# A change to a kernel

A Trainium2 kernel in raw Bass. Each change is traced through the code before it is run; then its result is given, and at the end why.

## The inputs

From the reference program:

~~~python
kernel_name = 'mk_adaln_ffn_d2_seqx_r4_a27a66'
~~~

The reference program's inputs, by name, type and shape:

~~~text
x: float32 [32, 64, 1024]
cond_128: float32 [32, 128]
fside_S_0: float32 [64]
L0_cond_weight: float32 [64, 16, 9]
L0_cond_c_weight: float32 [64, 128]
L0_ffn_w_up_codes: int32 [2818048]
L0_ffn_w_up_absmax: float32 [44032]
L0_ffn_b_up: float32 [2752]
L0_ffn_w_up_lora_a: float32 [1024, 16]
L0_ffn_w_up_lora_b: float32 [16, 2752]
L0_ffn_w_down_codes: int32 [2818048]
L0_ffn_w_down_absmax: float32 [44032]
L0_ffn_b_down: float32 [1024]
L0_ffn_w_down_lora_a: float32 [2752, 16]
L0_ffn_w_down_lora_b: float32 [16, 1024]
L1_cond_W0: float32 [128, 128]
L1_cond_b0: float32 [128]
L1_cond_W1: float32 [128, 128]
L1_cond_b1: float32 [128]
L1_cond_W2: float32 [128, 8]
L1_cond_b2: float32 [8]
L1_cond_weight: float32 [8, 64, 64, 1]
L1_cond_bias_k: float32 [8, 64]
L1_ffn_gate_w: float32 [8, 1024]
L1_ffn_gate_b: float32 [8]
L1_ffn_expert_w: float32 [8, 1024, 1024]
L1_ffn_expert_b: float32 [8, 1024]
~~~

## The kernel

This version passes the check below. Parts that the changes do not touch are left out, as marked.

~~~python
from contextlib import ExitStack
import concourse.bass as bass
import numpy as np
from concourse import mybir
F32 = mybir.dt.float32
F32R = mybir.dt.float32r
BF16 = mybir.dt.bfloat16
I32 = mybir.dt.int32
U32 = mybir.dt.uint32
ALU = mybir.AluOpType
ACT = mybir.ActivationFunctionType
AX = mybir.AxisListType
P = 128
B, CH, L = 32, 64, 1024
GROUPS, TAPS = 4, 9
GC = CH // GROUPS
J = P // GC
MB = L // J + 1
# ... lines 19 to 22 left out
CHUNK = 512
NC = N // CHUNK
CB = CHUNK // CH
JOBS = NC * UNITS
WT = 4 * UNITS
KT = L // P
R = 16
RS = 32
RK = 3 * RS
E = 8
# ... lines 33 to 39 stand in the diff
NS = (N + E * (ST - 1)) // ST
NSP = NS + 1
SC = NS * ST // P
ONEHOT = 5
EMPTY = 1 << 20
NF4 = np.array([-1.0, -0.6961928009986877, -0.5250730514526367, -0.39491748809814453, -0.28444138169288635,
                -0.18477343022823334, -0.09105003625154495, 0.0, 0.07958029955625534, 0.16093020141124725,
                0.24611230194568634, 0.33791524171829224, 0.44070982933044434, 0.5626170039176941,
                0.7229568362236023, 1.0], np.float32)
def nf4_terms():
    f, terms = NF4.astype(np.float64), []
# ... lines 51 to 61 left out
def wait(eng, sem, value):
    if isinstance(value, int) and value <= 0:
        return
    eng.wait_ge(sem, value)
# ... lines 66 to 71 left out
def program(nc, x_nat, x_conv, toep, cond_t, ctx_w_t, chan_bias, codes_up, codes_dn, am_up, am_dn, bias_up,
            lora_tab, lora_up_b, lora_dn_at, bias_dn, w0, b0, w1, b1, w2, b2, kern, kern_b, gate_t, gate_b, gate_pick,
            exp_w, exp_b, out):
    TERMS = nf4_terms()
    NCH = len(TERMS) - 1
    ctx = ExitStack()
    with ctx:
        def sem(name):
            return ctx.enter_context(nc.semaphore(name))
        def sb(stack, name, shape, dt=F32):
            return stack.enter_context(nc.sbuf_tensor(name, shape, dt))
# ... lines 83 to 87 left out
        ones = sb(ctx, "ones", [P, P])
# ... lines 89 to 94 left out
        conv = ExitStack()
# ... lines 96 to 110 left out
        low = ExitStack()
        wl = sb(low, "wl", [P, 2, 4, L], F32R)
        low.close()
        sb(conv, "even_whole", [P, 4, L])
        stage0 = sb(conv, "stage0", [P, KT, 2, CHUNK], F32R)
        conv.close()
        sb(conv, "even_whole_too", [P, 4, L])
        tz1 = sb(conv, "tz1", [P, 2, GROUPS, P])
        ctxd1 = sb(conv, "ctxd1", [P, B - LATE, CH], F32R)
        late_xcv = [sb(conv, f"late_xcv{i}", [P, 2, GROUPS, MB]) for i in range(1, 4)]
        conv.close()
        tail = ExitStack()
        sb(tail, "last_low", [P, 4, L])
        kerns = sb(tail, "kerns", [E, CH * CH])
        aggs = sb(tail, "aggs", [P, 2 * 512])
# ... lines 126 to 131 stand in the diff
        z32 = sb(dyn, "z32", [P, 2, L])
        bdg = sb(dyn, "bdg", [P, TILES, P])
        gts = sb(dyn, "gts", [P, KT, GQ])
        zt = sb(dyn, "zt", [P, L])
        lt = sb(dyn, "lt", [P, 2, P])
        dyn.close()
        term = sb(late, "term", [P, 2, L])
        codes = sb(late, "codes", [P, 2, L], I32)
# ... lines 140 to 160 left out
        xcv = ((xcv0, *early_xcv), (xcv0, *late_xcv))
        tz, ctxd = (tz0, tz1), (ctxd0, ctxd1)
        stages = (stage0, stage1, stage2, ring)
# ... lines 164 to 174 left out
        before = sb(moe, "before", [P, E, E])
# ... lines 176 to 205 left out
        through = sb(moe, "through", [P, E], I32)
# ... lines 207 to 211 left out
        pair = [ctx.enter_context(nc.psum_tensor(f"pair{i}", [P, 1024], F32)) for i in range(4)]
        bank = [pair[i // 2][:, i % 2 * 512:(i % 2 + 1) * 512] for i in range(8)]
        ident_ready, ones_ready = sem("ident_ready"), sem("ones_ready")
        mlp_const, kerns_in, ffn_const = sem("mlp_const"), sem("kerns_in"), sem("ffn_const")
        mlp_mm, mlp_act, mlp_dve, att_ready = sem("mlp_mm"), sem("mlp_act"), sem("mlp_dve"), sem("att_ready")
        agg_mm, agg_ready, aggs_stored, bdg_zero = sem("agg_mm"), sem("agg_ready"), sem("aggs_stored"), sem("bdg_zero")
        aggb_mm, aggb_ready = sem("aggb_mm"), sem("aggb_ready")
        ctx_const, ctx_mm, ctx_split, mask_ready, ctxd_ready, tz_in = (sem(n) for n in (
            "ctx_const", "ctx_mm", "ctx_split", "mask_ready", "ctxd_ready", "tz_in"))
        xcv_in = [sem(f"xcv_in{i}") for i in range(4)]
        conv_mm, x1h_ready, x1l_ready = sem("conv_mm"), sem("x1h_ready"), sem("x1l_ready")
        x1_stored = [sem(f"x1_stored{i}") for i in range(NC)]
        acc_in = [sem(f"acc_in{i}") for i in range(NC)]
        codes_in = [sem(f"codes_in{i}") for i in range(2)]
# ... lines 226 to 231 stand in the diff
        x1_used = sem("x1_used")
        up_mm, relu_done, hh_ready, hl_ready = sem("up_mm"), sem("relu_done"), sem("hh_ready"), sem("hl_ready")
        dn_mm, acc_added = sem("dn_mm"), sem("acc_added")
        bdg_in = sem("bdg_in")
        bdn_in, bias_added = sem("bdn_in"), sem("bias_added")
        z_mm, z_ready, z_tr, zt_ready, gate_mm, lt_ready, pick_mm, logit_ready = (sem(n) for n in (
            "z_mm", "z_ready", "z_tr", "zt_ready", "gate_mm", "lt_ready", "pick_mm", "logit_ready"))
        gts_in, digits_ready = sem("gts_in"), sem("digits_ready")
        z_stored = [sem(f"z_stored{i}") for i in range(2)]
        x_stored = [sem(f"x_stored{i}") for i in range(2)]
        iotas, route_const, route_dve, route_mm, row_ready, slot_mm, table_ready, tiles_ready = (sem(n) for n in (
            "iotas", "route_const", "route_dve", "route_mm", "row_ready", "slot_mm", "table_ready", "tiles_ready"))
        zidx_ready, xidx_ready = sem("zidx_ready"), sem("xidx_ready")
        zg_in = [sem(f"zg_in{i}") for i in range(4)]
        xg_in = [sem(f"xg_in{i}") for i in range(4)]
        xb_in = [sem(f"xb_in{i}") for i in range(4)]
        wraw_in = [[sem(f"wraw_in{b}{i}") for i in range(KT)] for b in range(2)]
        whr_ready, wlr_ready, chunk_mm = sem("whr_ready"), sem("wlr_ready"), sem("chunk_mm")
# ... lines 250 to 255 stand in the diff
            return wh[:, 1 - n // 4 % 2, n % 4]
        def low_part(n):
            return wl[:, n // 4 % 2, n % 4]
        block = ctx.enter_context(nc.Block())
        MLP_CONSTS = 9
        @block.sync
        def _(sp):
            for dst, src in ((ct[:], cond_t), (cwt[:], ctx_w_t), (cbias[:], chan_bias)):
                sp.dma_start(dst, src).then_inc(ctx_const, 16)
            sp.dma_start(tz0[:], toep).then_inc(tz_in, 16)
            def load_pair(p):
# ... lines 267 to 273 stand in the diff
            def load_lora(i, n):
                wait(sp, lora_ready, i * 8 + n)
                src = lora_up_b if n % 4 < 2 else lora_dn_at
                sp.dma_start(lora_raw[:], src[bass.ds(i * 4 + 2 * (n // 4) + n % 2, 1)].rearrange(
                    "a r n -> (a r) n")).then_inc(lora_in, 16)
            def load_scales(i, n):
                t = i * 4 + 2 * (n // 4) + n % 2
                wait(sp, scaled, i * 8 + n)
                if n % 4 < 2:
                    sp.dma_start(am[:, 0:P].rearrange("p (o n) -> p o n", o=1), am_up[bass.ds(t, 1)].rearrange(
                        "a k (o n) -> (a k) o n", o=1).broadcast_to([16, 8, P])).then_inc(am_in, 16)
                else:
                    sp.dma_start(am[:], am_dn[bass.ds(t, 1)].broadcast_to([64, 2, L])).then_inc(am_in, 16)
            def load_x1(i, q):
                if isinstance(i, int) and i == 0 and q < 2 * NC:
                    sp.wait_ge(x1_stored[q % NC], 16 * KT)
                    sp.wait_ge(x1_stored[NC - 1], 16 * KT)
                for kt in range(KT):
                    if kt < KT - 1:
                        sp.wait_ge(x1_used, i * (8 * (KT - 1)) + (KT - 1) * (q - 1) + kt + 1)
                    else:
                        sp.wait_ge(up_mm, i * 8 + q)
                    sp.dma_start(ring[:, kt].rearrange("p s t -> p (s t)").bitcast(F32),
                                 x1_dram[q % NC, kt]).then_inc(x1_in[kt], 16)
# ... lines 298 to 321 stand in the diff
            sp.wait_ge(up_mm, 1)
            sp.wait_ge(x1_stored[0], 16 * KT)
            sp.dma_start(tz1[:], toep).then_inc(tz_in, 16)
            for p in range(LATE // 2, B // 2):
                load_pair(p)
            load_codes(0, 4)
            load_lora(0, 4)
            for i in rounds(sp, UNITS // 2, last=True):
                for k in range(8):
                    if not isinstance(i, int) or i == 0 or k < 7:
                        load_codes(i, k + 5)
                    load_scales(i, k + 4)
                    if not isinstance(i, int) or i == 0 or k < 7:
# ... lines 335 to 337 left out
            sp.wait_ge(scaled, WT)
            sp.wait_ge(ab_mm, WT)
            for dst, src in ((cta[:], cond_t), (w0s[:], w0), (b0s[:], b0), (w1s[:], w1), (b1s[:], b1), (w2s[:], w2),
                             (b2s[:], b2), (kernb[:], kern_b), (gbs[:], gate_b)):
                sp.dma_start(dst, src).then_inc(mlp_const, 16)
            sp.dma_start(bdn[:], bias_dn.broadcast_to([P, L])).then_inc(bdn_in, 16)
            sp.wait_ge(dn_mm, TILES * (UNITS - 1))
            sp.dma_start(kerns[:], kern).then_inc(kerns_in, 16)
            load_x1(UNITS // 2, 2)
            load_x1(UNITS // 2, 3)
            def store_rows(c):
                for t in range(CT * c, CT * (c + 1)):
                    sp.wait_ge(acc_added, TILES * (UNITS - 1) + t + 1)
                    sp.dma_start(x_dram[t * P:(t + 1) * P], acc[:, t]).then_inc(x_stored[t % 2], 16)
            sp.dma_start(pick[:], gate_pick).then_inc(gts_in, 16)
            sp.wait_ge(bdg_zero, 1)
            sp.dma_start(gts[:], gate_t).then_inc(gts_in, 16)
# ... lines 355 to 358 left out
            def load_expert(e):
                for kt in range(KT):
                    if e > 1:
                        sp.wait_ge(wraw_in[e % 2][kt], 16 * (e // 2 + e % 2))
                    else:
                        sp.wait_ge(z_ready, KT * e + kt + 1)
                    sp.dma_start(wraw[:, e % 2, kt], exp_w[e, :, kt]).then_inc(wraw_in[e % 2][kt], 16)
            for kt in range(KT):
                sp.sem_inc(wraw_in[1][kt], 16)
            load_expert(0)
            load_expert(1)
            sp.wait_ge(tiles_ready, TABLES)
            for e in range(2, E):
                done = sp.value_load(through[0:1, e - 1:e], min_val=1, max_val=NS * KT + 1)
                sp.wait_ge(wlr_ready, done)
                load_expert(e)
        @block.gpsimd
        def _(pool):
            last_row = pool.to_reg(N - 1)
            nc.gpsimd.memset(ident[:], 0.0).then_inc(ident_ready, 1)
            nc.gpsimd.memset(ones[:], 1.0).then_inc(ones_ready, 1)
            pool.wait_ge(ident_ready, 1)
            nc.gpsimd.affine_select(out=ident[:], in_=ident[:], compare_op=ALU.not_equal, fill=1.0, base=0,
                                    pattern=[[-1, P]], channel_multiplier=1).then_inc(ident_ready, 1)
# ... lines 383 to 400 stand in the diff
                store_x1(3, kt)
            with pool.Fori(1, UNITS // 2) as i:
                for c in range(NC):
                    pool.wait_ge(acc_added, i * 32 + 4 * (c + 1))
                    pool.dma_start(acc[:, bass.ds(i + (CT * c - 1), 1)].rearrange("p a l -> p (a l)"),
                                   x_nat[bass.ds(i * P + (CT * c - 1) * P, P)], accum_op=ALU.add).then_inc(acc_in[c], 16)
            pool.wait_ge(term_ready, NCH * WT)
            nc.gpsimd.memset(bdg[:], 0.0).then_inc(bdg_zero, 1)
            pool.wait_ge(agg_ready, 2)
            for c in range(4):
                pool.dma_start(bd_dram.rearrange("b i o -> b (i o)").rearrange("b (g c n) -> c b g n", g=2, c=4)[c],
                               aggs[c * B:(c + 1) * B].rearrange("b (g n) -> b g n", g=2)).then_inc(aggs_stored, 16)
# ... lines 413 to 424 left out
            for i in rounds(pool, TILES // 2):
                for k in range(2):
                    wait(pool, z_ready, i * 2 + k + 1)
# ... lines 428 to 432 left out
            def gather_z(i, s):
                wait(pool, tr_mm, i * 4 + s - 3)
                pool.sem_inc(pool_passed, 1)
                rows = zidx[:, s % 4:s % 4 + 1]
                if isinstance(i, int) and 4 * i + s < 3:
                    rows = table[:, s:s + 1]
# ... lines 439 to 487 left out
        def _(act):
# ... lines 489 to 491 left out
            nc.scalar.activation(ctxp[:], bank[3][:, 0:CH], ACT.Copy).then_inc(ctx_split, 1)
            def perceptron(step):
                if step == 0:
                    act.wait_ge(mlp_mm, 1)
                    nc.scalar.activation(hid1[:], bank[2][:, 0:B], ACT.Gelu, bias=b0s[:, 0:1]).then_inc(mlp_act, 1)
                elif step == 1:
                    act.wait_ge(mlp_mm, 2)
                    nc.scalar.activation(hid2[:], bank[3][:, 0:B], ACT.Gelu, bias=b1s[:, 0:1]).then_inc(mlp_act, 1)
# ... lines 500 to 503 left out
            def aggregated(g):
                act.wait_ge(agg_mm, g + 1)
                nc.scalar.activation(aggs[:, g * 512:(g + 1) * 512], bank[2 + g], ACT.Copy).then_inc(agg_ready, 1)
            def look(out, n, m):
                sign, scale, bend = TERMS[m]
                return nc.scalar.activation(out, codes[:, n % 2], ACT.Relu, scale=scale, bias=-scale * bend)
            def head(i, n):
                act.wait_ge(codes_in[n % 2], i * 64 + 16 * (n // 2 + 1))
                unit = n // 4 - 2
                if isinstance(i, int) and i == 0 and n == 4:
                    act.wait_ge(conv_mm, B)
                if n % 4 < 2:
                    wait(act, up_mm, i * 8 + 4 * unit + 4)
                else:
                    wait(act, dn_mm, i * 32 + 4 * (4 * unit + 4))
                look(whole(n), n, 0).then_inc(head_ready, 1)
            def ramps(i, n, terms):
                for m in terms:
# ... lines 522 to 527 stand in the diff
                nc.scalar.activation(lora_t[:, n % 2], lora_raw[:], ACT.Copy).then_inc(lora_high_ready, 1)
            def high(i, n):
                act.wait_ge(w_ready, i * 8 + n + 1 + (n >= 4 and n % 4 == 0))
                nc.scalar.activation(high_part(n), whole(n), ACT.Copy).then_inc(wh_ready, 1)
            def relu(i, q):
                act.wait_ge(up_mm, i * 8 + q + 1)
                act.sem_inc(act_passed, 1)
                for s in range(2):
                    nc.scalar.activation(bank[s], bank[s], ACT.Relu,
                                         bias=bup[:, bass.ds(i * 4 + 2 * (q // 4) + s, 1)]).then_inc(relu_done, 1)
                wait(act, dn_mm, i * 32 + 4 * (q - 1))
# ... lines 539 to 589 stand in the diff
                    if not early and k % 4 in (0, 3):
                        high(i, k + 3)
                    lora_high(i, k + 4)
                    if k % 4 == 2:
                        ramps(i, k + 4, (3, 4))
                        high(i, k + 2)
                        high(i, k + 3)
                        ramps(i, k + 4, (5, 6))
                    else:
                        head(i, k + 4)
                        ramps(i, k + 4, range(1, 7))
                    if not early:
                        relu(i, k + 1)
# ... lines 603 to 616 left out
            def z_bias(i, p):
                act.wait_ge(z_mm, i * 2 + p + 1)
                wait(act, z_stored[p % 2], i * 16 + 16 * (p // 2))
# ... lines 620 to 652 left out
        def _(dve):
            def perceptron(step):
# ... lines 655 to 669 left out
                else:
                    dve.wait_ge(aggb_mm, 1)
                    for c in range(2):
                        rows = slice(64 * c, 64 * c + 64)
# ... lines 674 to 676 left out
            nc.vector.tensor_tensor(mask[:], ident[:, 0:B], ident[:, B:2 * B], ALU.add).then_inc(mask_ready, 1)
            dve.wait_ge(ctx_split, 1)
            nc.vector.tensor_tensor(ctxp[B:2 * B], bank[3][B:2 * B, 0:CH], ctxp[B:2 * B], ALU.subtract).then_inc(ctx_split, 1)
            dve.wait_ge(ctx_split, 2)
            dve.wait_ge(mask_ready, 1)
            def context(first, last):
                dst, at = (ctxd[0], first) if first < LATE else (ctxd[1], first - LATE)
                n = last - first
                nc.vector.tensor_tensor(dst[:, at:at + n], ctxp[:].rearrange("p (b o) -> p b o", b=1).broadcast_to([P, n, CH]),
                                        mask[:, first:last].rearrange("p (b o) -> p b o", o=1).broadcast_to([P, n, CH]),
                                        ALU.mult).then_inc(ctxd_ready, 1)
            context(0, CB)
            context(CB, LATE)
            def add_ramps(i, n, terms):
                for m in terms:
                    e = NCH * n + m - 1
                    dve.wait_ge(term_ready, i * (8 * NCH) + e + 1)
                    if m == 1:
                        dve.wait_ge(head_ready, i * 8 + n + 1)
                    else:
                        dve.wait_ge(term_added, i * (8 * NCH) + e)
                    op = ALU.add if TERMS[m][0] > 0 else ALU.subtract
# ... lines 699 to 705 stand in the diff
                else:
                    tile, by = whole(n), am[:]
                nc.vector.tensor_tensor(tile, tile, by, ALU.mult).then_inc(scaled, 1)
            def add_lora(i, n):
                if n >= 4 and n % 4 < 2:
# ... lines 711 to 715 left out
                nc.vector.tensor_tensor(whole(n), whole(n), pair[1][:], ALU.add).then_inc(w_ready, 1)
            def add_half(i, n, h):
# ... lines 718 to 720 left out
                nc.vector.tensor_tensor(both, both, pair[1][:].rearrange("p (c s n) -> p s c n", c=4, n=P),
                                        ALU.add).then_inc(w_ready, 1)
            def lora_low(i, n):
                dve.wait_ge(lora_high_ready, i * 8 + n + 1)
                nc.vector.tensor_tensor(lora_t[2 * RS:RK, n % 2], lora_raw[2 * RS:RK], lora_t[2 * RS:RK, n % 2],
                                        ALU.subtract).then_inc(lora_ready, 1)
            def low(i, n):
                dve.wait_ge(wh_ready, i * 8 + n + 1)
                nc.vector.tensor_tensor(low_part(n), whole(n), high_part(n), ALU.subtract).then_inc(wl_ready, 1)
            def hidden_low(i, q):
                dve.wait_ge(hh_ready, i * 8 + q + 1)
                h = 2 * (q % 2)
                nc.vector.tensor_tensor(hl[:, h:h + 2], pair[0][:].rearrange("p (s t) -> p s t", s=2), hh[:, h:h + 2],
                                        ALU.subtract).then_inc(hl_ready, 1)
            def add_down(i, q, j):
                dve.wait_ge(dn_mm, i * 32 + 4 * q + j + 1)
                a = acc[:, CT * (q % NC) + j]
                if isinstance(i, int) and i == 0 and q < NC:
                    dve.wait_ge(up_mm, 2 + q // 2)
                    dve.wait_ge(x1_stored[1 + q // 2], 16 * KT)
                    nc.vector.tensor_copy(a, pair[2 + j % 2][:]).then_inc(acc_added, 1)
                    return
                if j == 0 and q >= NC and not isinstance(i, int):
                    dve.wait_ge(acc_in[q - NC], i * 16)
                dve.wait_ge(acc_added, i * 32 + 4 * (q - NC) + j + 1)
# ... lines 746 to 805 stand in the diff
                        add_ramps(i, k + 4, (1,))
                        lora_low(i, k + 4)
                        add_ramps(i, k + 4, (2,))
                        add_down(i, k, 0)
                        add_ramps(i, k + 4, (3, 4))
                        add_down(i, k, 1)
                        add_ramps(i, k + 4, (5, 6, 7))
                    else:
                        if k % 4 != 2:
                            add_ramps(i, k + 4, (1,))
                        if k % 4 in (0, 3):
                            low(i, k + 3)
                        lora_low(i, k + 4)
# ... lines 819 to 986 left out
        def _(pe):
            mm = nc.tensor.matmul
# ... lines 989 to 996 left out
            mm(bank[3][:, 0:CH], ones[0:1, :], cbias[:], start=False, stop=True).then_inc(ctx_mm, 1)
            def perceptron(step):
                if step == 0:
                    pe.wait_ge(mlp_const, 16 * MLP_CONSTS)
                    pe.wait_ge(w_ready, WT)
                    mm(bank[2][:, 0:B], w0s[:], cta[:, 0:B], start=True, stop=True).then_inc(mlp_mm, 1)
                elif step == 1:
                    pe.wait_ge(mlp_act, 1)
                    mm(bank[3][:, 0:B], w1s[:], hid1[:], start=True, stop=True).then_inc(mlp_mm, 1)
                elif step == 2:
                    pe.wait_ge(mlp_act, 2)
                    mm(bank[3][0:B, 0:E], hid2[:], w2s[:], start=True, stop=False)
                    mm(bank[3][0:B, 0:E], ones[0:1, 0:B], b2s[:], start=False, stop=True).then_inc(mlp_mm, 1)
                elif step == 3:
                    pe.wait_ge(mlp_dve, 4)
                    nc.tensor.transpose(bank[2][0:E, 0:B], satt[:, E:2 * E], ident[0:B, 0:B]).then_inc(mlp_mm, 1)
                else:
                    pe.wait_ge(att_ready, 1)
                    mm(bank[3][:, 0:B], kernb[:], att_t[:], start=True, stop=True).then_inc(aggb_mm, 1)
            def aggregate(g):
                pe.wait_ge(aggb_ready, 2)
                pe.wait_ge(kerns_in, 16)
                for c in range(4):
# ... lines 1020 to 1042 stand in the diff
                wait(pe, w_ready, i * 8 + n - 1 + h)
                for c in range(4):
                    ins = mm(pair[1][:, c * 2 * P:(c + 1) * 2 * P], lora[:, (4 * h + c) * P:(4 * h + c + 1) * P],
                             lora_t[:].rearrange("p s n -> p (s n)"), start=True, stop=True)
                ins.then_inc(ab_mm, 1)
            def lora_product(i, n):
# ... lines 1049 to 1053 left out
                wait(pe, w_ready, i * 8 + n)
                for h in range(2):
                    if n % 4 < 2:
                        for c in range(4):
                            ins = mm(bank[2 + h][:, c * P:(c + 1) * P], lora[:, (4 * h + c) * P:(4 * h + c + 1) * P],
                                     lora_t[:, n % 2], start=True, stop=True)
                    else:
                        ins = mm(bank[2 + h], lora_t[:, n % 2], lora[:, h * 512:(h + 1) * 512], start=True, stop=True)
                ins.then_inc(ab_mm, 1)
            def up(i, q, between=None, halves=None):
                pe.wait_ge(wl_ready, i * 8 + 4 * (q // 4) + 2)
                wait(pe, hl_ready, i * 8 + q)
                for kt in range(KT):
                    if isinstance(i, int) and i == 0 and q < NC:
                        parts = stages[q]
                        if kt == 0:
                            pe.wait_ge(x1l_ready, CB * (q + 1))
                    else:
                        parts = ring
                        pe.wait_ge(x1_in[kt], i * 128 + 16 * (q - NC + 1))
                    for s in range(2):
                        c = slice(kt * P, (kt + 1) * P)
                        n = 4 * (q // 4) + s
                        ins = three(bank[s], high_part(n)[:, c], low_part(n)[:, c], parts[:, kt, 0], parts[:, kt, 1],
# ... lines 1078 to 1085 left out
            def down(i, q, between=None):
# ... lines 1087 to 1089 left out
                for j in range(CT):
                    wait(pe, acc_added, i * 32 + 4 * q + j - 1)
                    c = slice(j * P, (j + 1) * P)
                    for dh in range(2):
                        d = slice(dh * 512, (dh + 1) * 512)
                        for s in range(2):
                            n = 4 * (q // 4) + 2 + s
                            ins = three(bank[4 + 2 * (j % 2) + dh], hh[:, 2 * hp + s, c], hl[:, 2 * hp + s, c],
                                        high_part(n)[:, d], low_part(n)[:, d], s == 0, s == 1)
                    ins.then_inc(dn_mm, 1)
                    if j == 1 and between:
                        lora_product(*between)
            def last_whole(sums, c, hp, last):
                for dh in range(2):
                    d = slice(dh * 512, (dh + 1) * 512)
                    ins = three(sums[dh], hh[:, 2 * hp, c], hl[:, 2 * hp, c], high_part(2)[:, d], low_part(2)[:, d],
                                not last, last)
                return ins
            def last_halves(sums, c, hp, last):
                for k, (a, b) in enumerate(((hh, high_part(3)), (hh, low_part(3)), (hl, high_part(3)))):
                    for dh in range(2):
                        rows, d = slice(dh * 64, (dh + 1) * 64), slice(dh * 512, (dh + 1) * 512)
                        ins = mm(sums[dh], a[rows, 2 * hp + 1, c], b[rows, d], start=k == 0 and not last, stop=k == 2 and last)
                return ins
            def last_down(q):
# ... lines 1115 to 1117 left out
                for j in range(CT):
                    wait(pe, acc_added, i * 32 + 4 * q + j - 1)
                    c = slice(j * P, (j + 1) * P)
                    sums = [bank[4 + 2 * (j % 2) + dh] for dh in range(2)]
                    for k in (j % 2, 1 - j % 2):
                        ins = last_halves(sums, c, hp, k != j % 2) if k else last_whole(sums, c, hp, k != j % 2)
# ... lines 1124 to 1145 stand in the diff
                    down(i, k, (i, k + 4))
            for k in range(NC):
                if k < NC - 1:
                    up(UNITS // 2, k + 1).then_inc(up_mm, 1)
                    perceptron(2 * k)
                last_down(k)
                if k < 2:
                    perceptron(2 * k + 1)
            def z_product(i, p):
                wait(pe, z_ready, i * 2 + p - 1)
                for h in range(2):
                    rows = acc[:, i * 2 + p, h * 512:(h + 1) * 512]
                    ins = mm(bank[4 * (p % 2) + h], bdg[:, i * 2 + p], rows,
                             start=True, stop=True)
                ins.then_inc(z_mm, 1)
            def z_transposed(i, p):
                pe.wait_ge(z_ready, i * 2 + p + 1)
                wait(pe, zt_ready, i * 2 + p)
                for kt in range(KT):
                    ins = nc.tensor.transpose(pair[1][:, kt * P:(kt + 1) * P], z32[:, p % 2, kt * P:(kt + 1) * P], ident[:])
                ins.then_inc(z_tr, 1)
            def gate(i, p):
                pe.wait_ge(zt_ready, i * 2 + p + 1)
                wait(pe, lt_ready, i * 2 + p - 1)
                for kt in range(KT):
                    ins = mm(bank[6 + p][kt % 4 * GQ:(kt % 4 + 1) * GQ, 0:P], gts[:, kt], zt[:, kt * P:(kt + 1) * P],
                             start=kt < 4, stop=kt >= 4)
                ins.then_inc(gate_mm, 1)
# ... lines 1174 to 1203 left out
            for j in range(1, TILES):
                ins = mm(bank[0][:, j * E:P], ones_b[:], oh[:, 0:TILES - j].rearrange("p t e -> p (t e)"),
# ... lines 1206 to 1211 left out
            for t in range(TILES):
                pe.wait_ge(row_ready, t + 1)
                ins = mm(bank[3][:, 0:2 * SC], atrow[:, t], atcol[:, t].rearrange("p d c -> p (d c)"), start=t == 0,
# ... lines 1215 to 1220 left out
            def rows_transposed(i, s):
                pe.wait_ge(zg_in[s % 4], i * 16 + 16 * (s // 4 + 1))
                wait(pe, ztl_ready, i * 4 + s - 1)
                for kt in range(KT):
                    ins = nc.tensor.transpose(pair[2 + s % 2][:, kt * P:(kt + 1) * P], zg[:, s % 4, kt * P:(kt + 1) * P], ident[:])
                ins.then_inc(tr_mm, 1)
            def product(i, s):
                pe.wait_ge(ztl_ready, i * 4 + s + 1)
                wait(pe, y_ready, i * 4 + s - 1)
                for kt in range(KT):
                    pe.wait_ge(wlr_ready, i * 32 + KT * s + kt + 2)
                    for h in range(2):
                        d = slice(h * 512, (h + 1) * 512)
                        ins = three(bank[2 * (s % 2) + h], zth[:, s % 2, kt], ztl[:, s % 2, kt], whr[:, kt, d],
                                    wlr[:, kt, d], kt == 0, kt == KT - 1)
                    ins.then_inc(chunk_mm, 1)
# ... lines 1237 to 1245 left out
def layouts(x, cond_128, fside_S_0, L0_cond_weight, L0_cond_c_weight, L0_ffn_w_up_codes, L0_ffn_w_up_absmax,
            L0_ffn_b_up, L0_ffn_w_up_lora_a, L0_ffn_w_up_lora_b, L0_ffn_w_down_codes, L0_ffn_w_down_absmax, L0_ffn_b_down,
            L0_ffn_w_down_lora_a, L0_ffn_w_down_lora_b, L1_cond_W0, L1_cond_b0, L1_cond_W1, L1_cond_b1, L1_cond_W2,
            L1_cond_b2, L1_cond_weight, L1_cond_bias_k, L1_ffn_gate_w, L1_ffn_gate_b, L1_ffn_expert_w, L1_ffn_expert_b):
    def padded(a, axis, size):
        room = [(0, 0)] * a.ndim
        room[axis] = (0, size - a.shape[axis])
# ... lines 1253 to 1267 stand in the diff
    cu = tiles(L0_ffn_w_up_codes.reshape(HID, P, J)).transpose(0, 2, 3, 1)
    au = tiles(L0_ffn_w_up_absmax.reshape(HID, 16)).transpose(0, 2, 1)
    ad = L0_ffn_w_down_absmax.reshape(L, HID // 64).T
    ad = np.concatenate([ad, ad[-1:]]).reshape(NT, 2, L)
    kern = L1_cond_weight[..., 0]
    bias_up = tiles(L0_ffn_b_up)
    cd = tiles(L0_ffn_w_down_codes.reshape(L, HID).T)
    lora_a = tiles(L0_ffn_w_down_lora_a).transpose(0, 2, 1)
    lora_b = tiles(L0_ffn_w_up_lora_b.T).transpose(0, 2, 1)
    nothing = np.zeros_like(lora_a)
    return dict(
        x_nat=x.reshape(N, L), x_conv=x_conv, toep=toep.reshape(P, 2, GROUPS, P), cond_t=np.tile(cond_128.T, (1, P // B)),
        ctx_w_t=L0_cond_c_weight.T, chan_bias=fside_S_0.reshape(1, CH), codes_up=cu.reshape(NT, P, L), codes_dn=cd,
# ... lines 1281 to 1301 left out
~~~

## The check

Each version is built for the chip and then run in the instruction-level simulator with its race detector on. The run must end, and the outputs must be finite and agree with the reference within bounds. A version can fail by a data race, a semaphore race, a deadlock, NaN or inf, wrong values, a read of memory that it has not written, or a refusal by the build. The simulator fills memory that was never written with NaN and refuses most reads of bytes that still belong to an earlier tile.

## Change 1, to the kernel above

~~~diff
--- before.py
+++ after.py
@@ -33,7 +33,7 @@
 TILES = N // P
 CT = TILES // NC
 LATE = 24
-FIRST = 21
+HP = P // 2
 GQ = 32
 ST = P
 TABLES = 8
@@ -126,6 +126,11 @@
         tail.close()
         wf = sb(late, "wf", [P, 2, 4, L])
         wh = sb(late, "wh", [P, 2, 4, L], F32R)
+        odd = []
+        for k in range(2):
+            sb(conv, f"first_hidden{k}", [P, L])
+            odd.append(sb(conv, f"odd{k}", [P, L]))
+        conv.close()
         hh = sb(late, "hh", [P, 4, CHUNK], F32R)
         hl = sb(late, "hl", [P, 4, CHUNK], F32R)
         dyn = ExitStack()
@@ -226,6 +231,7 @@
         lora_in, lora_split, lora_high_ready, lora_ready = (sem(n) for n in (
             "lora_in", "lora_split", "lora_high_ready", "lora_ready"))
         am_in = sem("am_in")
+        odd_ready, odd_added, turn_mm = sem("odd_ready"), sem("odd_added"), sem("turn_mm")
         head_ready, term_ready, term_added, scaled, ab_mm, w_ready, wh_ready, wl_ready = (sem(n) for n in (
             "head_ready", "term_ready", "term_added", "scaled", "ab_mm", "w_ready", "wh_ready", "wl_ready"))
         x1_in = [sem(f"x1_in{i}") for i in range(KT)]
@@ -250,6 +256,8 @@
         tr_mm, zth_ready, ztl_ready, y_ready = sem("tr_mm"), sem("zth_ready"), sem("ztl_ready"), sem("y_ready")
         out_done = [sem(f"out_done{i}") for i in range(4)]
         act_passed, pool_passed, dve_passed = sem("act_passed"), sem("pool_passed"), sem("dve_passed")
+        def odd_term(e):
+            return odd[e % 2][:]
         def whole(n):
             return wf[:, n // 4 % 2, n % 4]
         def high_part(n):
@@ -267,7 +275,10 @@
                 wait(sp, conv_mm, 2 * p - 6)
                 sp.dma_start(xcv[2 * p // LATE][p % 4][:], x_conv[:, 2 * p:2 * p + 2]).then_inc(xcv_in[p % 4], 16)
             def load_codes(i, n):
-                wait(sp, term_ready, i * (8 * NCH) + NCH * (n - 1))
+                if isinstance(i, int) and i == 0 and n == 3:
+                    sp.wait_ge(odd_ready, NCH)
+                else:
+                    wait(sp, term_ready, i * (8 * NCH) + NCH * (n - 1))
                 src = codes_up if n % 4 < 2 else codes_dn
                 sp.dma_start(codes[:, n % 2], src[bass.ds(i * 4 + 2 * (n // 4) + n % 2, 1)].rearrange(
                     "a p n -> p (a n)")).then_inc(codes_in[n % 2], 16)
@@ -298,24 +309,21 @@
             load_pair(0)
             load_codes(0, 0)
             load_pair(1)
+            load_codes(0, 1)
             load_pair(2)
             load_lora(0, 0)
             load_scales(0, 0)
-            load_pair(3)
-            load_codes(0, 1)
-            load_pair(4)
+            for p in range(3, 8):
+                load_pair(p)
             load_lora(0, 1)
-            load_pair(5)
-            load_pair(6)
-            load_pair(7)
             load_pair(8)
+            load_pair(9)
+            load_codes(0, 2)
+            load_pair(10)
             load_scales(0, 1)
-            load_codes(0, 2)
-            load_pair(9)
-            load_pair(10)
-            load_lora(0, 2)
             load_pair(11)
             load_codes(0, 3)
+            load_lora(0, 2)
             load_scales(0, 2)
             load_lora(0, 3)
             load_scales(0, 3)
@@ -383,18 +391,30 @@
             def store_x1(c, kt):
                 pool.dma_start(x1_dram[c, kt], stages[c][:, kt].rearrange("p s t -> p (s t)").bitcast(F32)
                                ).then_inc(x1_stored[c], 16)
-            pool.wait_ge(x1l_ready, CB)
-            for kt in range(KT):
-                pool.wait_ge(conv_mm, CB + 1 + kt)
+            def add_odd(n, m):
+                e = NCH * (n // 2) + m - 1
+                pool.wait_ge(odd_ready, e + 1)
+                if m == 1:
+                    pool.wait_ge(head_ready, n + 1)
+                else:
+                    pool.wait_ge(odd_added, e)
+                op = ALU.add if TERMS[m][0] > 0 else ALU.subtract
+                nc.gpsimd.tensor_tensor(whole(n), whole(n), odd_term(e), op).then_inc(odd_added, 1)
+            for m in range(1, NCH + 1):
+                add_odd(1, m)
+                if m > 3:
+                    pool.wait_ge(x1l_ready, CB)
+                    store_x1(0, m - 4)
+            for kt in range(4, KT):
                 store_x1(0, kt)
             pool.wait_ge(x1l_ready, 2 * CB)
             for kt in range(KT):
-                pool.wait_ge(conv_mm, min(2 * CB + 1 + kt, FIRST))
                 store_x1(1, kt)
             pool.wait_ge(x1l_ready, 3 * CB)
-            for kt in range(KT):
-                pool.wait_ge(x1_used, KT - 1 + kt)
-                store_x1(2, kt)
+            for m in range(1, NCH + 1):
+                add_odd(3, m)
+                store_x1(2, m - 1)
+            store_x1(2, KT - 1)
             pool.wait_ge(x1l_ready, 4 * CB)
             for kt in range(KT):
                 wait(pool, dn_mm, kt // 2)
@@ -522,6 +542,15 @@
                     e = NCH * n + m - 1
                     wait(act, term_added, i * (8 * NCH) + e - 1)
                     look(term[:, e % 2], n, m).then_inc(term_ready, 1)
+            def odd_ramps(n, terms):
+                for m in terms:
+                    e = NCH * (n // 2) + m - 1
+                    wait(act, odd_added, e - 1)
+                    look(odd_term(e), n, m).then_inc(odd_ready, 1)
+            def odd_passed(n):
+                act.wait_ge(term_added, NCH * n)
+                act.wait_ge(odd_ready, NCH * (n + 1) // 2)
+                act.sem_inc(term_ready, NCH)
             def lora_high(i, n):
                 act.wait_ge(lora_in, i * 128 + 16 * (n + 1))
                 wait(act, ab_mm, i * 8 + n - (n % 4 != 2))
@@ -539,51 +568,57 @@
                 act.wait_ge(relu_done, i * 16 + 2 * (q + 1))
                 h = 2 * (q % 2)
                 nc.scalar.activation(hh[:, h:h + 2], pair[0][:].rearrange("p (s t) -> p s t", s=2), ACT.Copy).then_inc(hh_ready, 1)
-            def conv_high(k):
-                c, col = k // CB, k % CB * CH
-                act.wait_ge(conv_mm, k + 1)
-                nc.scalar.activation(stages[c][:, :, 0, col:col + CH], bank[4 + k % 4].rearrange("p (j o) -> p j o", j=J),
-                                     ACT.Copy).then_inc(x1h_ready, 1)
-            for k in range(FIRST):
-                conv_high(k)
-                if k == 0:
-                    head(0, 0)
-                if k < 3:
-                    ramps(0, 0, (k + 1,))
-                elif k == 3:
+            def conv_high(p):
+                c, col = 2 * p // CB, 2 * p % CB * CH
+                act.wait_ge(conv_mm, 2 * p + 2)
+                nc.scalar.activation(stages[c][:, :, 0, col:col + 2 * CH].rearrange("p j (b o) -> p j b o", b=2),
+                                     pair[2 + p % 2][:].rearrange("p (b j o) -> p j b o", b=2, j=J),
+                                     ACT.Copy).then_inc(x1h_ready, 2)
+            head(0, 0)
+            ramps(0, 0, (1,))
+            for p in range(LATE // 2):
+                conv_high(p)
+                if p == 0:
+                    ramps(0, 0, (2, 3))
+                elif p == 1:
+                    head(0, 1)
+                elif p == 3:
                     act.wait_ge(ffn_const, 32)
                     nc.scalar.activation(lora[:], lora_f[:], ACT.Copy).then_inc(lora_split, 1)
                     lora_high(0, 0)
-                elif k < 8:
-                    ramps(0, 0, (k,))
-                elif k == 8:
-                    head(0, 1)
-                elif k == 9:
-                    ramps(0, 1, (1,))
-                elif k == 10:
+                elif p < 7:
+                    ramps(0, 0, ((4,), None, (5,), (6,), (7,))[p - 2])
+                elif p == 7:
+                    lora_high(0, 1)
+                elif p == 8:
                     high(0, 0)
-                    lora_high(0, 1)
-                elif k < 17:
-                    ramps(0, 1, (k - 9,))
-                elif k == 17:
+                elif p == 9:
+                    odd_passed(1)
                     head(0, 2)
-                elif k == 18:
-                    ramps(0, 2, (1,))
-                elif k == 20:
+                elif p == 10:
                     high(0, 1)
+                if 0 < p < NCH + 1:
+                    odd_ramps(1, (p,))
             lora_high(0, 2)
-            ramps(0, 2, range(2, 8))
+            ramps(0, 2, (1,))
+            head(0, 3)
+            odd_ramps(3, (1,))
+            ramps(0, 2, (2, 3))
+            odd_ramps(3, (2,))
+            ramps(0, 2, (4, 5))
+            odd_ramps(3, (3,))
+            ramps(0, 2, (6, 7))
+            relu(0, 0)
+            odd_ramps(3, (4,))
             high(0, 2)
-            relu(0, 0)
-            for k in range(FIRST, LATE):
-                conv_high(k)
-            head(0, 3)
             lora_high(0, 3)
-            ramps(0, 3, range(1, 8))
+            odd_ramps(3, (5, 6, 7))
+            act.wait_ge(odd_added, 2 * NCH)
+            relu(0, 1)
             high(0, 3)
-            relu(0, 1)
-            for k in range(LATE, B):
-                conv_high(k)
+            for p in range(LATE // 2, B // 2):
+                conv_high(p)
+            odd_passed(3)
             for i in rounds(act, UNITS // 2):
                 for k in range(8):
                     early = isinstance(i, int) and k == 0
@@ -699,7 +734,12 @@
                     nc.vector.tensor_tensor(whole(n), whole(n), term[:, e % 2], op).then_inc(term_added, 1)
             def scale(i, n):
                 dve.wait_ge(am_in, i * 128 + 16 * (n + 1))
-                dve.wait_ge(term_added, i * (8 * NCH) + NCH * (n + 1))
+                if isinstance(i, int) and i == 0 and n in (1, 3):
+                    dve.wait_ge(odd_added, NCH * (n + 1) // 2)
+                    dve.wait_ge(term_added, NCH * n)
+                    dve.sem_inc(term_added, NCH)
+                else:
+                    dve.wait_ge(term_added, i * (8 * NCH) + NCH * (n + 1))
                 if n % 4 < 2:
                     tile = whole(n).rearrange("p (k n) -> p k n", n=P)
                     by = am[:, 0:P].rearrange("p (o n) -> p o n", o=1).broadcast_to([P, KT, P])
@@ -746,60 +786,52 @@
                 if isinstance(i, int) and i == UNITS // 2:
                     dve.wait_ge(bias_added, 4 * q + j + 1)
                 nc.vector.tensor_tensor(a, a, pair[2 + j % 2][:], ALU.add).then_inc(acc_added, 1)
-            def conv_low(k):
-                c, col = k // CB, k % CB * CH
-                dve.wait_ge(x1h_ready, k + 1)
-                nc.vector.tensor_tensor(stages[c][:, :, 1, col:col + CH], bank[4 + k % 4].rearrange("p (j o) -> p j o", j=J),
-                                        stages[c][:, :, 0, col:col + CH], ALU.subtract).then_inc(x1l_ready, 1)
-            for k in range(FIRST):
-                conv_low(k)
-                if k < 3:
-                    add_ramps(0, 0, (k + 1,))
-                elif k == 3:
+            def conv_low(p):
+                c, col = 2 * p // CB, 2 * p % CB * CH
+                dve.wait_ge(x1h_ready, 2 * p + 2)
+                parts = stages[c][:, :, :, col:col + 2 * CH].rearrange("p j s (b o) -> p s j b o", b=2)
+                nc.vector.tensor_tensor(parts[:, 1], pair[2 + p % 2][:].rearrange("p (b j o) -> p j b o", b=2, j=J),
+                                        parts[:, 0], ALU.subtract).then_inc(x1l_ready, 2)
+            add_ramps(0, 0, (1,))
+            for p in range(LATE // 2):
+                conv_low(p)
+                if p == 0:
+                    add_ramps(0, 0, (2, 3))
+                elif p == 3:
                     dve.wait_ge(lora_split, 1)
                     nc.vector.tensor_tensor(lora[RS:2 * RS], lora_f[RS:2 * RS], lora[RS:2 * RS],
                                             ALU.subtract).then_inc(lora_split, 1)
                     lora_low(0, 0)
-                elif k < 8:
-                    add_ramps(0, 0, (k,))
-                elif k == 8:
+                elif 1 < p < 7:
+                    add_ramps(0, 0, ((4,), None, (5,), (6,), (7,))[p - 2])
+                elif p == 7:
                     scale(0, 0)
-                elif k == 9:
+                    lora_low(0, 1)
+                elif p == 8:
                     add_lora(0, 0)
-                elif k == 10:
-                    add_ramps(0, 1, (1,))
-                elif k == 11:
+                elif p == 9:
                     low(0, 0)
-                    lora_low(0, 1)
-                elif k < 18:
-                    add_ramps(0, 1, (k - 10,))
-                elif k == 18:
                     scale(0, 1)
-                elif k == 19:
+                elif p == 10:
                     add_lora(0, 1)
-                else:
-                    add_ramps(0, 2, (1,))
             low(0, 1)
             lora_low(0, 2)
-            add_ramps(0, 2, range(2, 8))
+            add_ramps(0, 2, range(1, 8))
             scale(0, 2)
             add_lora(0, 2)
-            low(0, 2)
             dve.wait_ge(up_mm, 1)
             dve.wait_ge(x1_stored[0], 16 * KT)
             context(LATE, B)
             hidden_low(0, 0)
-            for k in range(FIRST, LATE):
-                conv_low(k)
-            add_ramps(0, 3, (1,))
+            low(0, 2)
             lora_low(0, 3)
-            add_ramps(0, 3, range(2, 8))
             scale(0, 3)
             add_lora(0, 3)
+            hidden_low(0, 1)
+            conv_low(LATE // 2)
             low(0, 3)
-            hidden_low(0, 1)
-            for k in range(LATE, B):
-                conv_low(k)
+            for p in range(LATE // 2 + 1, B // 2):
+                conv_low(p)
             for i in rounds(dve, UNITS // 2):
                 for k in range(8):
                     if isinstance(i, int) and k == 0:
@@ -1020,23 +1052,32 @@
                     j = 4 * g + c
                     ins = mm(bank[2 + g][c * B:(c + 1) * B], att_t[:], kerns[:, j * 512:(j + 1) * 512], start=True, stop=True)
                 ins.then_inc(agg_mm, 1)
-            def conv(k):
-                h, p = k // LATE, k // 2
-                if k % 2 == 0:
-                    pe.wait_ge(xcv_in[p % 4], 16 * (p // 4 + 1))
+            def conv(p):
+                h, k = 2 * p // LATE, 2 * p
+                pe.wait_ge(xcv_in[p % 4], 16 * (p // 4 + 1))
                 if k in (0, LATE):
                     pe.wait_ge(tz_in, 16 * (h + 1))
                 if k in (0, CB, LATE):
                     pe.wait_ge(ctxd_ready, (0, CB, LATE).index(k) + 1)
-                wait(pe, x1l_ready, k - 3)
-                whole_bank = bank[4 + k % 4].rearrange("p (j o) -> p j o", j=J)
-                mm(whole_bank, ones[:].bitcast(F32R), ctxd[h][:, k - LATE * h:k - LATE * h + 1].broadcast_to([P, J, CH]),
-                   start=True, stop=False)
-                for g in range(GROUPS):
-                    for d in range(2):
-                        ins = mm(whole_bank[:, :, g * GC:(g + 1) * GC], xcv[h][p % 4][:, k % 2, g, d:d + P], tz[h][:, d, g],
-                                 start=False, stop=g == GROUPS - 1 and d == 1)
-                ins.then_inc(conv_mm, 1)
+                wait(pe, x1l_ready, k - 2)
+                sums = [bank[4 + (k + b) % 4].rearrange("p (j o) -> p j o", j=J) for b in range(2)]
+                for turn in range(2):
+                    for g in range(GROUPS):
+                        for part in (1, 0):
+                            for r in range(2):
+                                rows, b, d = slice(r * HP, (r + 1) * HP), r ^ turn, r ^ part
+                                js = slice(0, J) if part else slice(r * J // 2, (r + 1) * J // 2)
+                                ins = mm(sums[b][:, js, g * GC:(g + 1) * GC], xcv[h][p % 4][rows, b, g, d:d + P],
+                                         tz[h][rows, d, g, js.start * GC:js.stop * GC], start=turn == g == 0 and part == 1,
+                                         stop=turn == 1 and part == 0 and g == GROUPS - 1)
+                                if turn == 0 and part == 0 and g == GROUPS - 1:
+                                    ins.then_inc(turn_mm, 1)
+                    if turn == 0:
+                        for b in range(2):
+                            mm(sums[b], ones[:].bitcast(F32R), ctxd[h][:, k + b - LATE * h:k + b + 1 - LATE * h].broadcast_to(
+                                [P, J, CH]), start=False, stop=False)
+                        pe.wait_ge(turn_mm, 2 * (p + 1))
+                ins.then_inc(conv_mm, 2)
             def lora_pair(i, n, h):
                 if h == 0:
                     pe.wait_ge(lora_ready, i * 8 + n + 1)
@@ -1124,22 +1165,20 @@
                     ins.then_inc(dn_mm, 1)
                     if q == 2 and 0 < j < 3:
                         aggregate(j - 1)
-            for k in range(FIRST):
-                conv(k)
-                if k == 6:
+            for p in range(LATE // 2):
+                conv(p)
+                if p == 7:
                     pe.wait_ge(lora_split, 2)
                     lora_product(0, 0)
-                elif k == 15:
+                elif p == 9:
                     lora_product(0, 1)
             up(0, 0, (0, 2)).then_inc(up_mm, 1)
-            for k in range(FIRST, LATE):
-                conv(k)
             for i in rounds(pe, UNITS // 2):
                 for k in range(8):
                     if isinstance(i, int) and k == 0:
                         up(i, k + 1, (0, 3)).then_inc(up_mm, 1)
-                        for b in range(LATE, B):
-                            conv(b)
+                        for p in range(LATE // 2, B // 2):
+                            conv(p)
                         pe.wait_ge(x1l_ready, B)
                     else:
                         up(i, k + 1, halves=(i, k + 3) if k % 4 == 2 else None).then_inc(up_mm, 1)
@@ -1253,15 +1292,15 @@
         return np.pad(a, room)
     half = TAPS // 2
     xp = np.pad(x, ((0, 0), (0, 0), (half, J * MB - L - half)))
-    x_conv = xp.reshape(B, GROUPS, GC, MB, J).transpose(2, 4, 0, 1, 3).reshape(P, B, GROUPS, MB)
+    x_conv = xp.reshape(B, GROUPS, GC, MB, J).transpose(4, 2, 0, 1, 3).reshape(P, B, GROUPS, MB)
     w = L0_cond_weight.reshape(GROUPS, GC, GC, TAPS)
-    toep = np.zeros((GC, J, 2, GROUPS, J, GC), w.dtype)
+    toep = np.zeros((J, GC, 2, GROUPS, J, GC), w.dtype)
     for d in range(2):
         for jp in range(J):
             for j in range(J):
                 tap = J * d + jp - j
                 if 0 <= tap < TAPS:
-                    toep[:, jp, d, :, j, :] = w[:, :, :, tap].transpose(2, 0, 1)
+                    toep[jp, :, d, :, j, :] = w[:, :, :, tap].transpose(2, 0, 1)
     def tiles(a):
         full = a[:HID - 64].reshape(NT - 1, 2, 64, *a.shape[1:]).swapaxes(1, 2).reshape(NT - 1, P, *a.shape[1:])
         return np.concatenate([full, a[None, HID - 64:].repeat(2, 0).reshape(1, P, *a.shape[1:])])
~~~

### Trace

1. The hunks in order.
- Constants: FIRST goes, HP = 64 comes.
- Allocation: odd0 and odd1, with pads, on the `conv` stack over hh/hl.
- Semaphores odd_ready, odd_added, turn_mm; helper `odd_term`.
- `load_codes`: special wait for n == 3. Sync load order reshuffled.
- Pool: `add_odd` for units 1 and 3 among the x1 stores; pacing waits removed.
- Scalar: `odd_ramps`, `odd_passed`, pairwise `conv_high`, new order.
- Vector: `scale` for n = 1, 3, pairwise `conv_low`, new order.
- PE: `conv` over pairs, with 64-row tiles, banks 4..7.
- Host: the partition order of x_conv and toep becomes (J, GC).

2. Do odd0/odd1 hit live bytes? They follow wh: pad 4 KiB, odd0 4 KiB, pad 4 KiB, odd1 4 KiB. After `conv.close()`, hh and hl (8 KiB each) take the same range, so odd0 = hh[:,2:4] and odd1 = hl[:,2:4]. relu(0,0) and hidden_low(0,0) write only halves 0:2, the pads. The first writer of hh[:,2:4] is relu(0,1), after `act.wait_ge(odd_added, 2 * NCH)` on the same queue; hidden_low(0,1) waits on hh_ready 2, which follows. Nothing grows. Whether lines 96 to 110 place another early buffer there cannot be seen.

3. Term counters, with NCH = 7. Unit 0 gives term_ready 7 and term_added 7. Unit 1 uses e = 0..6 on the odd pair. `odd_passed(1)` waits term_added 7 and odd_ready 7, then adds 7: term_ready 14. All earlier term_ready increments must have landed, since term_added 7 consumed them. `scale(0, 1)` waits odd_added 7 and term_added 7, then adds 7: term_added 14. Unit 2's first ramp has e = 14 and needs 13, so it waits for that. Units 2 and 3 take both counters to 21, then 28, and the loop's first e = 28 needs 27. Each semaphore still has one incrementing engine, and each bulk increment is fenced by its own wait; no wait can be met by a wrong increment.

4. Slots. `odd_ramps` for e waits odd_added e-1, so slot e%2 was consumed at e-2; at e = 7 it needs 6. Pool waits odd_ready e+1, then head_ready n+1 (2 and 4; heads are issued 0,1,2,3) or odd_added e. The Trainium skill warns that consecutive Pool instructions are no barrier; here the semaphore waits supply it. The GpSimd tensor_tensor here, an add or subtract on SBUF fp32, is legal. Every byte of odd is written by `look` before its read.

5. Is codes[:,1] overwritten early? `load_codes(0, 3)` waits odd_ready 7, the last read of unit 1. n = 4 needs term_ready 21, unit 2 done. n = 5 needs 28, which comes only from odd_passed(3), after odd_ready 14. Safe.

6. Arithmetic of conv. Row half r holds jp = 4r..4r+3; tap = 8d + jp - j must lie in 0..8. For r=0, d=1 and for r=1, d=0 all j can be nonzero: part 1, js 0..8. For r=0, d=0 only j ≤ 3: js 0..4. For r=1, d=1 only j ≥ 4: js 4..8. Part 0 has exactly these. Host: transpose(4,2,0,1,3) gives (J,GC,B,G,MB), and toep[jp,:,d,:,j,:] has (in, group, out), matching w's transpose(2,0,1). Turns 0 and 1 together give each bank both halves, and the ones product adds the context once.

7. Written bits. The chained `turn==g==0 and part == 1` holds for one matmul per bank: r=0 on the first bank, r=1 on the second. It covers all 128 partitions, so it clears the whole bank; other g then overwrite clear bits and part 0 accumulates. No second start hits that bank in the pair.

8. Could two row tiles meet in one bank? The skill's PSUM page names that collision. In turn 0, r=0 writes sums[0] and r=1 writes sums[1]; turn 1 swaps them. Between stands `pe.wait_ge(turn_mm, 2 * (p + 1))`, and each pair adds exactly 2, one from each tile's last matmul. The ones products in front of that wait use all 128 rows, not a row tile disjoint from either half, so each shares row groups with the tile before it. A return to a bank two pairs later waits x1l_ready k-2 = 2(p-1), i.e. conv_low(p-2). conv_mm rides on the last matmul only; the TensorE page states that matmuls, across tiles too, complete in program order, so r=0's last write to the second bank is covered.

9. Shapes. pair[2 + p%2] is banks 4,5 or 6,7, matching (k+b)%4. 1024 = 2·8·64, viewed p j b o; stage columns col..col+128. Each operand has three free dims, as `add_half` also has. conv_low has one PSUM input. x1h and x1l rise by 2, and every threshold printed (CB multiples, B) is even.

10. Deadlock, early part. pair 7 needs conv_mm 8, that is conv(3), which needs conv_low(1); scalar and vector reach it with only term 1..3 work and codes 0 and 1, loaded earlier. load_lora(0,1) waits lora_ready 1, given at vector p=3. Scalar p=7 then gets lora_in 32. Pool after add m=4 waits x1l_ready 8 (conv_low(3)); scalar's e=5 at p=6 needs odd_added 4 and e=6 at p=7 needs 5, no cycle. load_scales(0,1) needs scaled 1 (vector p=7), which needs pair 7 only; pair 11 follows. high(0,0) at p=8 needs add_lora(0,0), whose product came after conv(7). lora_product(0,1) after conv(9) needs w_ready 1, from vector p=8. high(0,1) at p=10 needs add_lora(0,1) at p=10, after conv_low(10), whose conv_high precedes it.

11. Deadlock, later part. Pool's unit 3 waits x1l_ready 24, conv_low(11), already passed when scalar reaches e=9 (odd_added 8). Unit 2's ramps are all before relu(0,0), so add_lora(0,2) needs only the product inside up(0,0). high(0,2) follows it, low(0,2) follows that, then lora_low(0,3) feeds the product in up(0,1), whose up_mm 2 lets relu(0,1) run. high(0,3) gets w_ready 4 before hidden_low(0,1). conv(12) needs x1l_ready 22 and the late tables, loaded after up_mm 1 and x1_stored[0]; conv(14) needs conv_low(12). It drains.

12. Removed waits. The pool's conv_mm and x1_used waits guarded no bytes of these stores: x1l_ready still covers each chunk, and stores only read. Overwriting stage0 still follows x1_stored[0]. Whether FIRST is used in left-out lines cannot be seen.

13. Weighing: no printed line yields a fault. The riskiest new access is the swapped row tile in turn 1, closed by `pe.wait_ge(turn_mm, 2 * (p + 1))`; next is odd over hh/hl, closed by `act.wait_ge(odd_added, 2 * NCH)`. The forecast is a pass, with remaining doubt on row-tile ordering around the ones products and on unseen allocation.

Verdict before the run: it passes the check (chance of passing: 80 in 100).

### Result

The version passed the check. It also gave the right result on a Trainium2 chip.

## Why change 1 passed

A near version failed with a data race:

~~~text
RaceCondition: Single-core race (core 0)
WRITE(odd) without proper synchronization with prior op READ(stage0) which is DVE instruction #6, but this WRITE is only synchronized with DVE instructions through #5.
Prior Instruction I-3992 : DVE TensorTensor out=[dt.float32r@stage0_set+512:[[8192, 128], [1024, 8], [1, 128]]] in=[dt.float32@pair2_set:[[1024, 128], [64, 8], [512, 2], [1, 64]], dt.float32r@stage0_set:[[8192, 128], [1024, 8], [1, 128]]] op=AluOpType.subtract  update:S[x1l_ready]+=2
[cut]
~~~

From that version to this one:

~~~diff
--- before.py
+++ after.py
@@ -126,7 +126,10 @@
         tail.close()
         wf = sb(late, "wf", [P, 2, 4, L])
-        odd = sb(conv, "odd", [P, 2, L])
+        wh = sb(late, "wh", [P, 2, 4, L], F32R)
+        odd = []
+        for k in range(2):
+            sb(conv, f"first_hidden{k}", [P, L])
+            odd.append(sb(conv, f"odd{k}", [P, L]))
         conv.close()
-        wh = sb(late, "wh", [P, 2, 4, L], F32R)
         hh = sb(late, "hh", [P, 4, CHUNK], F32R)
         hl = sb(late, "hl", [P, 4, CHUNK], F32R)
@@ -255,5 +258,5 @@
         act_passed, pool_passed, dve_passed = sem("act_passed"), sem("pool_passed"), sem("dve_passed")
         def odd_term(e):
-            return odd[:, e % 2]
+            return odd[e % 2][:]
         def whole(n):
             return wf[:, n // 4 % 2, n % 4]
@@ -611,4 +614,5 @@
             lora_high(0, 3)
             odd_ramps(3, (5, 6, 7))
+            act.wait_ge(odd_added, 2 * NCH)
             relu(0, 1)
             high(0, 3)
~~~

The place that could break most easily is where the two odd-term buffers lie. `stage0` is 32 KiB a partition and is allocated behind the 16 KiB `even_whole`. From the base that `wf` likely shares, it would run from 16 to 48 KiB, past the 32 KiB `wf` and through `wh[:, 0]`.

The near version put `odd` (8 KiB) straight behind `wf`. Its message names a WRITE(odd) against the READ(stage0) of a Vector subtract with `update:S[x1l_ready]+=2`, which is `conv_low`. The writer is not named; the only printed write to `odd` is the `look` in `odd_ramps`. For its first term `wait(act, odd_added, e - 1)` is skipped, since `e - 1` is negative, and no earlier wait printed on that queue puts the write behind the first `conv_low`.

In this version `wh` is allocated first, so both buffers start beyond `stage0`. Pads put `odd0` on `hh[:, 2:4]` and `odd1` on `hl[:, 2:4]`; relu(0,0) and hidden_low(0,0) write only halves 0:2.

The new place needs its own order: `act.wait_ge(odd_added, 2 * NCH)` holds relu(0,1) until the Pool has read all 14 terms, and hidden_low(0,1) waits for `hh_ready` 2. The rule, from the message and the code: a write to shared bytes needs a semaphore chain from every earlier reader on another engine.

The trace in hindsight. The forecast was right. Step 2 decided it, with the pads and the `odd_added` wait. It left one thing untested: it looked for early buffers only in "lines 96 to 110", although the printed `stage0`, 32 KiB behind 16 KiB, is the early buffer that the near version's `odd` hit.

Step 2's doubt about unseen allocation and step 12's about FIRST rested on left-out lines; the pass settles both for the simulator. Step 8's row-tile doubt drew no error in the simulator, and the chip run gave the right result.

To carry over. When a buffer is laid over a region that other allocation stacks reuse, add up in bytes how far each earlier tenant reaches, and find a semaphore chain from that tenant's last reader and to the next tenant's first writer.
